# A change to a kernel

A Trainium2 kernel in raw Bass. Each change is traced through the code before it is run; then its result is given, and at the end why.

## The inputs

The reference program's inputs, by name, type and shape:

~~~text
L0_attn_x: float32 [8, 512, 128]
L0_attn_Wq: float32 [128, 128]
L0_attn_bq: float32 [128]
L0_attn_Wk: float32 [128, 128]
L0_attn_bk: float32 [128]
L0_attn_Wv: float32 [128, 128]
L0_attn_bv: float32 [128]
L0_attn_Wo: float32 [128, 128]
L0_attn_bo: float32 [128]
L0_attn_Wpk: float32 [128, 128]
L0_attn_bpk: float32 [128]
L0_attn_Wpq: float32 [128, 128]
L0_attn_bpq: float32 [128]
L0_attn_rel_emb: float32 [128, 128]
L0_ffn_W_r: float32 [128, 128]
L0_ffn_W_k: float32 [128, 128]
L0_ffn_W_v: float32 [128, 128]
L0_ffn_mu_r: float32 [128]
L0_ffn_mu_k: float32 [128]
L1_attn_Wq: float32 [128, 128]
L1_attn_Wk: float32 [128, 128]
L1_attn_Wv: float32 [128, 128]
L1_attn_u: float32 [16, 8]
L1_attn_v: float32 [16, 8]
L1_attn_Wo: float32 [128, 128]
L1_attn_bo: float32 [128]
L1_ffn_w1_w: float32 [512, 128]
L1_ffn_w1_s: float32 [512]
L1_ffn_w2_w: float32 [512, 128]
L1_ffn_w2_s: float32 [512]
L1_ffn_h1_w: float32 [512, 512]
L1_ffn_h1_s: float32 [512]
L1_ffn_h2_w: float32 [512, 512]
L1_ffn_h2_s: float32 [512]
L1_ffn_w3_w: float32 [128, 512]
L1_ffn_w3_s: float32 [128]
~~~

## The kernel

This version passes the check below. Parts that the changes do not touch are left out, as marked.

~~~python
from contextlib import ExitStack
import concourse.bass as bass
from concourse import mybir
F32 = mybir.dt.float32
BF16 = mybir.dt.bfloat16
U32 = mybir.dt.uint32
ALU = mybir.AluOpType
ACT = mybir.ActivationFunctionType
AX = mybir.AxisListType
B, T, C = 8, 512, 128
H = 16
DH = C // H
NT = T // 128
NHEAD = B * H
SPAN = 64
REL = 2 * SPAN
HID = 512
KH = HID // 128
EPS = 1e-5
Q_PART = [0, 0, 0, 1, 1, 2]
K_PART = [0, 1, 2, 0, 1, 0]
NTERM = len(Q_PART)
SR = NTERM * DH
R0 = SR + 3
R1 = 2 * SR
KHI, KLO, QLO, QHI = range(4)
GROUP = 4
NG = NHEAD // GROUP
UNROLL = 8
SCORE_AHEAD = 6
CORR_AHEAD, KEY_AHEAD, LOAD_AHEAD = 4, 6, 7
PITCH_A = SPAN + T + SPAN
PITCH_B = 3 * REL
WIN = 2 * REL
VC = DH + 1
VW = 32
BASE = 32
SCALE = {0: (3 * DH) ** -0.5, 1: DH ** -0.5}
def build(nc, t):
    top = ExitStack()
    with top:
        sems, held = {}, ExitStack()
        def sem(name):
            if name not in sems:
                sems[name] = held.enter_context(nc.semaphore(name))
            return sems[name]
        def start_phase():
            with nc.Block() as block:
                @block.sync
                def _(sp):
                    for handle in sems.values():
                        sp.sem_inc(handle, BASE)
        def end_phase():
            with nc.Block() as block:
                @block.sync
                def _(sp):
                    for handle in sems.values():
                        sp.sem_clear(handle)
            held.close()
            sems.clear()
        bank = [top.enter_context(nc.psum_tensor(f"bank{i}", [128, 512], F32)) for i in range(8)]
        def dram(name, shape, dt):
            return nc.dram_tensor(name, shape, dt, kind="Internal").ap()
# ... lines 64 to 70 left out
        def tables_phase():
            with ExitStack() as ctx:
                def sb(name, shape, dt=F32):
                    return ctx.enter_context(nc.sbuf_tensor(name, shape, dt))
# ... lines 75 to 85 left out
                rest, krest = sb("rest", [C, 2, REL]), sb("krest", [H, REL + T])
                ones, zeros = sb("ones", [SR, T], BF16), sb("zeros", [128, T], BF16)
                zf = sb("zf", [128, 3 * REL])
                bias = sb("bias", [C, 4])
# ... lines 90 to 93 left out
                with nc.Block() as block:
                    @block.sync
                    def _(sp):
# ... lines 97 to 112 left out
                        for i in range(3):
                            sp.dma_start(table[:, SR + i, 0:REL], kparts[i][:, 0:REL]).then_inc(s_out, 16)
                            sp.dma_start(table[:, SR + i, REL:2 * REL], zeros[0:H, 0:REL]).then_inc(s_out, 16)
                        for b in range(B):
                            own = slice(b * H, b * H + H)
                            sp.dma_start(stack[0][own, SR:R0, KLO, :], ones[:, :]).then_inc(s_out, 16)
                            sp.dma_start(stack[0][own, SR:R0, KHI, :], ones[:, :]).then_inc(s_out, 16)
                            sp.dma_start(stack[0][own, SR:R0, QLO, :], zeros[0:SR, :]).then_inc(s_out, 16)
                            for i in range(3):
                                sp.dma_start(stack[0][own, SR + i, QHI, :], kparts[i][:, REL:REL + T]).then_inc(s_out, 16)
                        n_out = 4 * (2 + 2 * NT) + 2 * NTERM + 6 + 6 * B
                        sp.wait_ge(s_out, BASE + 16 * n_out)
                    @block.tensor
                    def _(pe):
                        pe.wait_ge(s_in, BASE + 16 * 8)
                        pe.matmul(bank[0][:, 0:REL], wpk[:, :], relt[:, :], start=True, stop=True).then_inc(s_ps, 1)
                        pe.matmul(bank[1][:, 0:REL], wpq[:, :], relt[:, :], start=True, stop=True).then_inc(s_ps, 1)
                        pe.wait_ge(s_e, BASE + 4)
                        pe.matmul(bank[2][0:H, 0:REL + 1], negblock[:, :], e[:, :], start=True, stop=True).then_inc(s_kps, 1)
                    @block.scalar
                    def _(act):
                        act.wait_ge(s_in, BASE + 16 * 8)
                        nc.scalar.activation(sc[:, 0:1], cols[:, 0:1], ACT.Identity, scale=SCALE[0]).then_inc(s_col, 1)
                        nc.scalar.activation(sc[:, 1:2], cols[:, 3:4], ACT.Identity, scale=SCALE[0]).then_inc(s_col, 1)
                        act.wait_ge(s_ps, BASE + 2)
                        nc.scalar.activation(pk[:, :], bank[0][:, 0:REL], ACT.Identity, bias=cols[:, 2:3]).then_inc(s_pk, 1)
                        act.wait_ge(s_col, BASE + 2)
                        nc.scalar.activation(pq[:, :], bank[1][:, 0:REL], ACT.Identity, bias=sc[:, 1:2], scale=SCALE[0]).then_inc(s_pk, 1)
                    @block.vector
                    def _(v):
# ... lines 143 to 146 left out
                        v.wait_ge(s_pk, BASE + 2)
                        v.tensor_tensor(bias[:, QLO:QLO + 1], sc[:, 0:1], pq[:, 0:1], ALU.add).then_inc(s_d, 1)
                        v.tensor_tensor(bias[:, QHI:QHI + 1], sc[:, 0:1], pq[:, last:REL], ALU.add).then_inc(s_d, 1)
                        v.tensor_tensor(bias[:, KLO:KLO + 1], cols[:, 1:2], pk[:, 0:1], ALU.add).then_inc(s_d, 1)
                        v.tensor_tensor(bias[:, KHI:KHI + 1], cols[:, 1:2], pk[:, last:REL], ALU.add).then_inc(s_d, 1)
                        v.tensor_scalar(d[:, 0, :], pq[:, :], pq[:, 0:1], None, ALU.subtract).then_inc(s_d, 1)
# ... lines 153 to 180 left out
                part = [sb(f"part{i}", [C, 4, T], BF16) for i in range(3)]
                left = sb("left", [C, 4, T])
                vt = sb("vt", [128, H, NT, VC])
                n_out = 2 * NTERM + 1
# ... lines 185 to 189 left out
                with nc.Block() as block:
                    @block.sync
                    def _(sp):
# ... lines 193 to 195 left out
                        with sp.Fori(0, B) as b:
# ... lines 197 to 204 left out
                            for j in range(NTERM):
                                rows = slice(DH * j, DH * j + DH)
                                sp.dma_start(stack[0][own, rows, KHI:KLO + 1, :], part[K_PART[j]][:, KHI:KLO + 1, :]).then_inc(p_out, 16)
                                sp.dma_start(stack[0][own, rows, QLO:QHI + 1, :], part[Q_PART[j]][:, QLO:QHI + 1, :]).then_inc(p_out, 16)
                            sp.wait_ge(p_v, BASE + b + 1)
                            sp.sem_inc(held_off, 1)
# ... lines 211 to 214 left out
                    def _(pe):
                        pe.wait_ge(w_in, BASE + 16 * 4)
                        with pe.Fori(0, B) as b:
                            pe.wait_ge(x_in, BASE + 16 * b + 16)
                            pe.wait_ge(p_full, BASE + b)
                            pe.wait_ge(p_v, BASE + b)
                            pe.matmul(bank[0][:, :], wq[:, :], xt[:, :], start=True, stop=True).then_inc(p_ps, 1)
                            pe.matmul(bank[1][:, :], wk[:, :], xt[:, :], start=True, stop=True).then_inc(p_ps, 1)
                            for n in range(NT):
                                last = pe.matmul(bank[2][:, n * 128:(n + 1) * 128], xt[:, n * 128:(n + 1) * 128], wv[:, :],
                                                 start=True, stop=True)
                            last.then_inc(v_ps, 1)
                    @block.scalar
                    def _(act):
                        with act.Fori(0, B) as b:
                            act.wait_ge(p_ps, BASE + 2 * b + 2)
                            act.wait_ge(p_lo, BASE + b)
                            for arr, src, scale in ((QLO, 0, SCALE[0]), (QHI, 0, SCALE[0]), (KLO, 1, 1.0), (KHI, 1, 1.0)):
                                last = nc.scalar.activation(full[:, arr, :], bank[src][:, :], ACT.Identity,
                                                            bias=bias[:, arr:arr + 1], scale=scale)
                            last.then_inc(p_full, 1)
                            act.wait_ge(p_full, BASE + b + 1)
                            act.wait_ge(p_out, BASE + 16 * n_out * b)
                            nc.scalar.copy(part[0][:, :, :], full[:, :, :]).then_inc(p_hi, 1)
                    @block.vector
                    def _(v):
# ... lines 241 to 243 left out
                        with v.Fori(0, B) as b:
# ... lines 245 to 251 left out
                            v.wait_ge(p_hi, BASE + b + 1)
                            v.tensor_tensor(left[:, :, :], full[:, :, :], part[0][:, :, :], ALU.subtract).then_inc(p_rest, 1)
                            v.wait_ge(p_rest, BASE + b + 1)
                            v.tensor_copy(part[1][:, :, :], left[:, :, :]).then_inc(p_mid, 1)
                            v.wait_ge(p_mid, BASE + b + 1)
                            v.tensor_tensor(part[2][:, :, :], left[:, :, :], part[1][:, :, :], ALU.subtract).then_inc(p_lo, 1)
        def attention_phase(layer):
            rel = layer == 0
            with ExitStack() as ctx:
                def sb(name, shape, dt=F32):
                    return ctx.enter_context(nc.sbuf_tensor(f"a{layer}_{name}", shape, dt))
                def s(name):
                    return sem(f"a{layer}_{name}")
                rows = R0 if rel else R1
                stk = [sb(f"stk{i}", [rows, 4, T], BF16) for i in range(UNROLL)]
                vs = sb("vs", [128, GROUP * NT * VC + VW - VC])
                prob = [sb(f"prob{i}", [128, NT, T]) for i in range(2)]
                probt = [sb(f"probt{i}", [128, NT, T]) for i in range(GROUP)]
                negmax = [sb(f"negmax{i}", [128, NT]) for i in range(2)]
                ident = sb("ident", [128, 128])
                mask = sb("mask", [128, 128], U32)
                outs = sb("outs", [128, T])
                if rel:
                    tab = [sb(f"tab{i}", [R0, 2 * REL], BF16) for i in range(UNROLL)]
                    keyside = [sb(f"keyside{i}", [128, T]) for i in range(2)]
                    sheared = [sb(f"sheared{i}", [128, T]) for i in range(4)]
                    corr = [sb(f"corr{i}", [128, NT, REL]) for i in range(2)]
                    band = [sb(f"band{i}", [128, NT, WIN]) for i in range(2)]
                score = bank[0:4]
                other, rbank, tbank, cbank = bank[4:8]
                s_const, s_pad, held_off = s("const"), s("pad"), s("held_off")
                stk_in = [s(f"stk_in{i}") for i in range(UNROLL)]
                v_in = s("v_in")
                score_mm, fixed, mid_fixed, added, maxed, exped = (s(n) for n in ("score_mm", "fixed", "mid_fixed", "added", "maxed", "exped"))
                turned, copied, pv_mm, out_copied, out_written = (s(n) for n in ("turned", "copied", "pv_mm", "out_copied", "out_written"))
                if rel:
                    key_mm, key_copied, a_written, corr_mm, corr_copied, b_written = (
                        s(n) for n in ("key_mm", "key_copied", "a_written", "corr_mm", "corr_copied", "b_written"))
                    sheared_in = [s(f"sheared_in{i}") for i in range(4)]
                    band_in = [s(f"band_in{i}") for i in range(2)]
                poskey_in = s("poskey_in")
                class Head:
                    def __init__(self, i, at):
                        self.i, self.slot = i + at // UNROLL, at % UNROLL
                        self.n = UNROLL * i + at
                    def use(self, ring):
                        return (UNROLL // ring) * self.i + self.slot // ring
                def cut(n):
                    return min(T, 128 * n + (REL + SPAN if rel else 128))
                def fix_cols(n):
                    a = 128 * n + (SPAN if rel else 0)
                    return a, min(T, a + 128)
                def mid_cols(n):
                    return 128 * n + 1, min(T, 128 * n + 129)
                def win_cols(n):
                    a, e = 128 * n - SPAN, 128 * n - SPAN + WIN
                    return max(a, 0), min(e, T), max(a, 0) - a
                def hold(q, event, value):
                    q.wait_ge(event, BASE + value)
                    q.sem_inc(held_off, 1)
                per_stk = 32
                def head_load(sp, h):
                    j = h.slot
                    if rel:
                        sp.dma_start(stk[j][:, :, :], stack[0][h.n]).then_inc(stk_in[j], 16)
                        sp.dma_start(tab[j][:, :], table[h.n % H]).then_inc(stk_in[j], 16)
                    else:
                        sp.dma_start(stk[j][0:SR, KLO:QHI + 1, :], stack[1][h.n, 0:SR]).then_inc(stk_in[j], 16)
                        sp.dma_start(stk[j][SR:R1, QLO:QHI + 1, :], stack[1][h.n, SR:R1, 1:3, :]).then_inc(stk_in[j], 16)
                def shear_a_write(sp, h):
                    hold(sp, key_copied, h.n + 1)
                    sp.dma_start(shear_a[h.slot % 4, :, SPAN:SPAN + T], keyside[h.slot % 2][:, :]).then_inc(a_written, 16)
                def shear_a_read(sp, h):
                    hold(sp, a_written, 16 * (h.n + 1))
                    skew = bass.AP(shear_a.tensor, (h.slot % 4) * 128 * PITCH_A, [[PITCH_A + 1, 128], [1, T]])
                    sp.dma_start(sheared[h.slot % 4][:, :], skew).then_inc(sheared_in[h.slot % 4], 16)
                def shear_b_write(sp, h):
                    hold(sp, corr_copied, h.n + 1)
                    dst = shear_b[h.slot % 4].rearrange("(n p) c -> p n c", p=128)[:, :, REL:2 * REL]
                    sp.dma_start(dst, corr[h.slot % 2][:, :, :]).then_inc(b_written, 16)
                def shear_b_read(sp, h):
                    hold(sp, b_written, 16 * (h.n + 1))
                    skew = bass.AP(shear_b.tensor, (h.slot % 4) * T * PITCH_B + REL,
                                   [[PITCH_B - 1, 128], [128 * PITCH_B, NT], [1, WIN]])
                    sp.dma_start(band[h.slot % 2][:, :, :], skew).then_inc(band_in[h.slot % 2], 16)
                def sync_step(sp, i, j, left):
                    n = UNROLL * i + j
                    if rel and left > CORR_AHEAD:
                        shear_a_write(sp, Head(i, j + CORR_AHEAD + 1))
                    if rel and left > 1:
                        hold(sp, added, 4 * (n + 1))
                        shear_b_read(sp, Head(i, j + 2))
                    if rel and left > 2:
                        shear_b_write(sp, Head(i, j + 3))
                    if left > LOAD_AHEAD - 1:
                        hold(sp, maxed, 4 * n)
                        head_load(sp, Head(i, j + LOAD_AHEAD))
                    if rel and left > CORR_AHEAD:
                        shear_a_read(sp, Head(i, j + CORR_AHEAD + 1))
                start_phase()
                with nc.Block() as block:
                    @block.sync
                    def _(sp):
                        if rel:
                            head_load(sp, Head(0, 0))
                        sp.dma_start(vs[:, 0:GROUP * NT * VC], values[0]).then_inc(v_in, 16)
                        sp.dma_start(ident[:, :], t["ident"]).then_inc(s_const, 16)
                        sp.dma_start(mask[:, :], t[f"mask{layer}"]).then_inc(s_const, 16)
                        if not rel:
                            for i in range(UNROLL):
                                for j in range(NTERM):
                                    sp.dma_start(stk[i][SR + DH * j:SR + DH * j + DH, KLO, :],
                                                 t["poskey"][K_PART[j]]).then_inc(poskey_in, 16)
                        for j in range(1 if rel else 0, LOAD_AHEAD):
                            head_load(sp, Head(0, j))
                        if rel:
                            for j in range(4):
                                shear_a_write(sp, Head(0, j))
                                shear_a_read(sp, Head(0, j))
                            shear_b_write(sp, Head(0, 0))
                            shear_a_write(sp, Head(0, 4))
                            shear_a_read(sp, Head(0, 4))
                            shear_b_read(sp, Head(0, 0))
                            shear_b_write(sp, Head(0, 1))
                            shear_b_read(sp, Head(0, 1))
                            shear_b_write(sp, Head(0, 2))
                        with sp.Fori(0, NHEAD // UNROLL - 1) as i:
                            for j in range(UNROLL):
                                sync_step(sp, i, j, NHEAD)
                        for j in range(UNROLL):
                            sync_step(sp, NHEAD // UNROLL - 1, j, UNROLL - 1 - j)
                        sp.wait_ge(out_written, BASE + 16 * NG)
                    def score_tile(pe, h, n):
                        tile, k = 4 * h.n + n, stk[h.slot]
                        q = slice(128 * n, 128 * n + 128)
                        c = cut(n)
                        if n == 0:
                            pe.wait_ge(stk_in[h.slot], BASE + per_stk * (h.i + 1))
                        pe.wait_ge(exped, BASE + tile - 3)
                        lo = SR if rel else R1
                        pe.matmul(score[n][:, 0:c], k[0:lo, QLO, q], k[0:lo, KLO, 0:c], start=True, stop=True)
                        khi = KHI if rel else KLO
                        if c < T:
                            pe.matmul(score[n][:, c:T], k[:, QHI, q], k[:, khi, c:T], start=True, stop=True)
                        pe.wait_ge(fixed, BASE + tile)
                        if not rel:
                            pe.wait_ge(mid_fixed, BASE + tile)
                        a, e = fix_cols(n)
                        last = pe.matmul(other[:, 0:e - a], k[:, QHI, q], k[:, khi, a:e], start=True, stop=True)
                        if not rel:
                            a, e = mid_cols(n)
                            last = pe.matmul(other[:, 128:128 + e - a], k[0:SR, QLO, q], k[0:SR, KLO, a:e],
                                             start=True, stop=True)
                        last.then_inc(score_mm, 1)
                    def turn(pe, h, k):
                        if k == 0:
                            pe.wait_ge(exped, BASE + 4 * h.n + 4)
                        pe.wait_ge(copied, BASE + 4 * h.n + k)
                        for n in range(NT):
                            last = pe.transpose(tbank[:, n * 128:(n + 1) * 128], prob[h.slot % 2][:, n, k * 128:(k + 1) * 128], ident[:, :])
                        last.then_inc(turned, 1)
                    def weigh(pe, h, k):
                        if k == 0:
                            pe.wait_ge(v_in, BASE + 16 * (h.use(GROUP) + 1))
                            pe.wait_ge(out_copied, BASE + h.use(GROUP))
                        pe.wait_ge(copied, BASE + 4 * h.n + k + 1)
                        for j in range(GROUP):
                            at = VC * (NT * j + k)
                            pe.matmul(cbank[32 * j:32 * j + VW, :], vs[:, at:at + VW], probt[j][:, k, :],
                                      start=(k == 0), stop=(k == NT - 1)).then_inc(pv_mm, 1)
                    def key_side(pe, h, corrs):
                        pe.wait_ge(stk_in[h.slot], BASE + per_stk * (h.i + 1))
                        pe.wait_ge(key_copied, BASE + h.n)
                        pe.wait_ge(corr_copied, BASE + corrs)
                        pe.matmul(rbank[:, :], tab[h.slot][:, 0:REL], stk[h.slot][:, KLO, :], start=True, stop=True).then_inc(key_mm, 1)
                    def correction(pe, h, keys):
                        pe.wait_ge(sheared_in[h.slot % 4], BASE + 16 * (h.use(4) + 1))
                        pe.wait_ge(key_copied, BASE + keys)
                        pe.wait_ge(corr_copied, BASE + h.n)
                        for n in range(NT):
                            q = slice(128 * n, 128 * n + 128)
                            pe.matmul(rbank[:, q], sheared[h.slot % 4][:, q], ident[:, :], start=True, stop=False)
                            last = pe.matmul(rbank[:, q], stk[h.slot][0:SR, QLO, q], tab[h.slot][0:SR, REL:2 * REL], start=False, stop=True)
                        last.then_inc(corr_mm, 1)
                    def ahead(i, j, k, tiles):
                        return Head(i, j + (k + tiles) // NT), (k + tiles) % NT
                    def tensor_step(pe, i, j, left):
                        own = Head(i, j)
                        for k in range(NT):
                            if left >= (k + SCORE_AHEAD) // NT:
                                score_tile(pe, *ahead(i, j, k, SCORE_AHEAD))
                            turn(pe, own, k)
                            if k and j % GROUP == GROUP - 1:
                                weigh(pe, own, k - 1)
                            if rel and k == 1 and left >= KEY_AHEAD:
                                key_side(pe, Head(i, j + KEY_AHEAD), own.n + CORR_AHEAD)
                        if rel and left >= CORR_AHEAD:
                            keys = own.n + KEY_AHEAD + 1 if left >= KEY_AHEAD else NHEAD
                            correction(pe, Head(i, j + CORR_AHEAD), keys)
                        if j % GROUP == GROUP - 1:
                            weigh(pe, own, NT - 1)
                    @block.tensor
                    def _(pe):
                        pe.wait_ge(s_const, BASE + 32)
                        if not rel:
                            pe.wait_ge(poskey_in, BASE + 16 * UNROLL * NTERM)
                        if rel:
                            for j in range(KEY_AHEAD):
                                key_side(pe, Head(0, j), 0)
                            for j in range(CORR_AHEAD):
                                correction(pe, Head(0, j), KEY_AHEAD)
                        for n in range(SCORE_AHEAD):
                            score_tile(pe, *ahead(0, 0, 0, n))
                        pe.wait_ge(s_pad, BASE + 1)
                        with pe.Fori(0, NHEAD // UNROLL - 1) as i:
                            for j in range(UNROLL):
                                tensor_step(pe, i, j, NHEAD)
                        for j in range(UNROLL):
                            tensor_step(pe, NHEAD // UNROLL - 1, j, UNROLL - 1 - j)
                    def fix(v, h, n):
                        tile = 4 * h.n + n
                        v.wait_ge(score_mm, BASE + tile + 1)
                        a, e = fix_cols(n)
                        v.sem_inc(held_off, 1)
                        v.copy_predicated(score[n][:, a:e], mask[:, 0:e - a], other[:, 0:e - a]).then_inc(fixed, 1)
                        v.wait_ge(fixed, BASE + tile + 1)
                        if rel:
                            if n == 0:
                                v.wait_ge(band_in[h.slot % 2], BASE + 16 * (h.use(2) + 1))
                            a, e, w = win_cols(n)
                            v.tensor_tensor(score[n][:, a:e], score[n][:, a:e], band[h.slot % 2][:, n, w:w + e - a], ALU.add).then_inc(added, 1)
                            v.wait_ge(added, BASE + tile + 1)
                        else:
                            a, e = mid_cols(n)
                            v.sem_inc(held_off, 1)
                            v.copy_predicated(score[n][:, a:e], ident[:, 0:e - a].bitcast(U32), other[:, 128:128 + e - a]).then_inc(mid_fixed, 1)
                            v.wait_ge(mid_fixed, BASE + tile + 1)
                        if n == 0:
                            v.wait_ge(exped, BASE + 4 * (h.n - 1))
                        v.tensor_reduce(negmax[h.slot % 2][:, n:n + 1], score[n][:, :], AX.X, ALU.max, negate=True).then_inc(maxed, 1)
                    def key_out(v, h):
                        v.wait_ge(key_mm, BASE + h.n + 1)
                        v.wait_ge(a_written, BASE + 16 * (h.n - 1))
                        v.tensor_copy(keyside[h.slot % 2][:, :], rbank[:, :]).then_inc(key_copied, 1)
                    @block.vector
                    def _(v):
                        v.memset(vs[:, GROUP * NT * VC:], 0.0).then_inc(s_pad, 1)
                        v.wait_ge(s_const, BASE + 32)
                        if rel:
                            for j in range(KEY_AHEAD):
                                key_out(v, Head(0, j))
                        for n in range(SCORE_AHEAD):
                            fix(v, *ahead(0, 0, 0, n))
                        def vector_step(i, j, left):
                            for k in range(NT):
                                if left >= (k + SCORE_AHEAD) // NT:
                                    fix(v, *ahead(i, j, k, SCORE_AHEAD))
                                if rel and k == 1 and left >= KEY_AHEAD:
                                    key_out(v, Head(i, j + KEY_AHEAD))
                        with v.Fori(0, NHEAD // UNROLL - 1) as i:
                            for j in range(UNROLL):
                                vector_step(i, j, NHEAD)
                        for j in range(UNROLL):
                            vector_step(NHEAD // UNROLL - 1, j, UNROLL - 1 - j)
                    def exp_tile(act, h, n):
                        act.wait_ge(maxed, BASE + 4 * h.n + n + 1)
                        if n == 0:
                            act.wait_ge(turned, BASE + 4 * (h.n - 1))
                        nc.scalar.activation(prob[h.slot % 2][:, n, :], score[n][:, :], ACT.Exp,
                                             bias=negmax[h.slot % 2][:, n:n + 1]).then_inc(exped, 1)
                    def copy_turned(act, h, k):
                        act.wait_ge(turned, BASE + 4 * h.n + k + 1)
                        act.wait_ge(pv_mm, BASE + 16 * h.use(GROUP))
                        nc.scalar.copy(probt[h.slot % GROUP][:, k, :], tbank[:, :]).then_inc(copied, 1)
                    def corr_out(act, h):
                        act.wait_ge(corr_mm, BASE + h.n + 1)
                        act.wait_ge(b_written, BASE + 16 * (h.n - 1))
                        nc.scalar.copy(corr[h.slot % 2][:, :, :], rbank[:, :].rearrange("p (n r) -> p n r", n=NT)).then_inc(corr_copied, 1)
                    @block.scalar
                    def _(act):
                        if rel:
                            for j in range(CORR_AHEAD):
                                corr_out(act, Head(0, j))
                        for n in range(SCORE_AHEAD - 1):
                            exp_tile(act, *ahead(0, 0, 0, n))
                        def scalar_step(i, j, left):
                            own = Head(i, j)
                            for k in range(NT):
                                copy_turned(act, own, k)
                                if left >= (k + SCORE_AHEAD - 1) // NT:
                                    exp_tile(act, *ahead(i, j, k, SCORE_AHEAD - 1))
                            if rel and left >= CORR_AHEAD:
                                corr_out(act, Head(i, j + CORR_AHEAD))
                            if j % GROUP == GROUP - 1:
                                g = own.use(GROUP)
                                hold(act, pv_mm, 16 * (g + 1))
                                if left:
                                    act.dma_start(vs[:, 0:GROUP * NT * VC], values[g + 1]).then_inc(v_in, 16)
                                act.wait_ge(out_written, BASE + 16 * g)
                                nc.scalar.copy(outs[:, :], cbank[:, :]).then_inc(out_copied, 1)
                                hold(act, out_copied, g + 1)
                                act.dma_start(heads_out[bass.ts(g, GROUP)], outs[:, :]).then_inc(out_written, 16)
                        with act.Fori(0, NHEAD // UNROLL - 1) as i:
                            for j in range(UNROLL):
                                scalar_step(i, j, NHEAD)
                        for j in range(UNROLL):
                            scalar_step(NHEAD // UNROLL - 1, j, UNROLL - 1 - j)
        def dense_phase(layer):
            first = layer == 0
            with ExitStack() as ctx:
                def sb(name, shape, dt=F32):
                    return ctx.enter_context(nc.sbuf_tensor(f"d{layer}_{name}", shape, dt))
                def s(name):
                    return sem(f"d{layer}_{name}")
                loads = []
                def const(name, shape, src, dt=F32):
                    tile = sb(name, shape, dt)
                    loads.append((tile, src))
                    return tile
                ident = const("ident", [128, 128], t["ident"])
                wo = const("wo", [C, C], t["WoT"] if first else t["Wo"])
                bo = const("bo", [128, C], (t["bo"] if first else t["bo1"]).partition_broadcast(128))
                if first:
                    w_r, w_k, w_v = (const(n, [C, C], t[n]) for n in ("W_rT", "W_kT", "W_vT"))
# ... lines 576 to 587 left out
                    rot = sb("rot", [C, 4, T])
                    left = sb("left", [C, 4, T])
                    part = [sb(f"part{i}", [C, 4 * T + 2], BF16) for i in range(3)]
                    vt = sb("vt", [128, H, NT, VC])
                else:
                    w1, w2 = (const(n, [C, HID], t[n]) for n in ("w1T", "w2T"))
                    h1, h2 = (const(n, [128, KH, HID], t[n].rearrange("(k p) o -> p k o", p=128)) for n in ("h1T", "h2T"))
# ... lines 595 to 602 left out
                stats, mv = sb("stats", [128, NT, 6]), sb("mv", [128, NT, 2])
                veps, rstd, half = sb("veps", [128, NT]), sb("rstd", [128, NT]), sb("half", [128, NT])
                drop = sb("drop", [128, NT, C])
                c_in, ready, held_off = s("c_in"), s("ready"), s("held_off")
                e = {n: s(n) for n in (
                    "x_in", "head_in", "recip", "normed", "out_mm", "biased", "summed",
                    "st1", "mv1", "ve1", "rs1", "x1", "tr1", "xt1", "f_stored",
                    "st2", "mv2", "ve2", "rs2", "x2", "gated", "added")}
                if first:
                    e |= {n: s(n) for n in ("delta", "mixed", "k_mm", "r_mm", "kr", "kact", "sig", "kv_mm", "tr2", "xt2",
                                            "qk_mm", "v_mm", "qk", "r1", "r2", "rot", "hi", "left", "mid", "lo", "vt", "written")}
                else:
                    e |= {n: s(n) for n in ("w1_mm", "w2_mm", "silu", "ha", "h1_mm", "hb", "h2_mm", "hc", "o_mm")}
                def norm_vector(v, b, src, dst, i):
# ... lines 617 to 628 left out
                def norm_pool(p, b, i):
                    p.wait_ge(e[f"mv{i}"], BASE + b + 1)
                    p.sem_inc(held_off, 1)
                    p.tensor_scalar(veps[:, :], mv[:, :, 1], EPS, None, ALU.add).then_inc(e[f"ve{i}"], 1)
                    p.wait_ge(e[f"ve{i}"], BASE + b + 1)
                    p.tensor_tensor(rstd[:, :], veps[:, :], half[:, :], ALU.pow).then_inc(e[f"rs{i}"], 1)
                def flip(pe, dst, src, event):
                    for n in range(NT):
                        last = pe.transpose(dst[:, n * 128:(n + 1) * 128], src[:, n, :], ident[:, :])
                    last.then_inc(event, 1)
                def by_token(pe, dst, src, w, event):
                    for n in range(NT):
                        last = pe.matmul(dst[:, n * 128:(n + 1) * 128], src[:, n * 128:(n + 1) * 128], w, start=True, stop=True)
                    last.then_inc(event, 1)
                n_written = 5 * NTERM + 1
                uvs_in, fill = s("uvs_in"), s("fill")
                start_phase()
                with nc.Block() as block:
                    @block.sync
                    def _(sp):
                        for tile, src in loads:
                            dst = tile[:, :] if len(tile.shape) == 2 else tile[:, :, :]
                            sp.dma_start(dst, src).then_inc(c_in, 16)
                        with sp.Fori(0, B) as b:
# ... lines 653 to 659 left out
                            sp.dma_start(sums[:, :], rep).then_inc(e["head_in"], 16)
                            old = t["x"][b] if first else resid[b]
                            sp.dma_start(xin[:, :, :], old.rearrange("(n p) c -> p n c", p=128)).then_inc(e["x_in"], 16)
                            sp.wait_ge(e["x2"], BASE + b + 1)
# ... lines 664 to 685 left out
                    def _(pe):
                        pe.wait_ge(c_in, BASE + 16 * len(loads))
                        with pe.Fori(0, B) as b:
                            pe.wait_ge(e["normed"], BASE + b + 1)
# ... lines 690 to 695 left out
                            if first:
                                flip(pe, bank[1], x1, e["tr1"])
                                pe.wait_ge(e["mixed"], BASE + b + 1)
                                pe.matmul(bank[2][:, :], w_k[:, :], xk[:, :], start=True, stop=True).then_inc(e["k_mm"], 1)
                                pe.wait_ge(e["vt"], BASE + b)
                                by_token(pe, bank[3], xr, w_r[:, :], e["r_mm"])
# ... lines 702 to 707 left out
                                pe.matmul(bank[0][:, :], wq[:, :], xt2[:, :], start=True, stop=True)
                                pe.matmul(bank[1][:, :], wqs[:, :], xt2[:, :], start=True, stop=True).then_inc(e["qk_mm"], 1)
                                by_token(pe, bank[3], xt2, wv[:, :], e["v_mm"])
                            else:
                                flip(pe, bank[7], x1, e["tr1"])
                                pe.wait_ge(e["xt1"], BASE + b + 1)
                                for m in range(KH):
                                    col = slice(128 * m, 128 * m + 128)
                                    pe.matmul(bank[m][:, :], w1[:, col], xt1[:, 1:1 + T], start=True, stop=True).then_inc(e["w1_mm"], 1)
                                    pe.matmul(bank[4 + m][:, :], w2[:, col], xt1[:, 1:1 + T], start=True, stop=True).then_inc(e["w2_mm"], 1)
                                pe.wait_ge(e["ha"], BASE + KH * b + KH)
                                for m in range(KH):
# ... lines 720 to 736 left out
                    def _(p):
                        p.memset(half[:, :], -0.5).then_inc(ready, 1)
                        p.wait_ge(ready, BASE + 1)
                        with p.Fori(0, B) as b:
                            norm_pool(p, b, 1)
                            norm_pool(p, b, 2)
                            if first:
                                p.wait_ge(e["qk"], BASE + b + 1)
                                p.tensor_tensor(rot[:, 1, :], qv[:, 1, :], trig[:, 1, :], ALU.mult)
                                p.tensor_tensor(rot[:, 3, :], qv[:, 1, :], trig[:, 3, :], ALU.mult).then_inc(e["r1"], 1)
                    @block.scalar
                    def _(act):
                        act.wait_ge(c_in, BASE + 16 * len(loads))
                        if first:
                            nc.scalar.activation(uvs[:, :], uv[:, :], ACT.Identity, scale=SCALE[1]).then_inc(uvs_in, 1)
                            act.wait_ge(uvs_in, BASE + 1)
                        with act.Fori(0, B) as b:
                            act.wait_ge(e["tr1"], BASE + b + 1)
                            nc.scalar.copy(xt1[:, 1:1 + T], bank[1 if first else 7][:, :]).then_inc(e["xt1"], 1)
                            if first:
                                act.wait_ge(e["r_mm"], BASE + b + 1)
# ... lines 758 to 784 left out
                    def _(v):
                        if first:
# ... lines 787 to 790 left out
                            v.wait_ge(fill, BASE + 5)
                        v.wait_ge(c_in, BASE + 16 * len(loads))
                        with v.Fori(0, B) as b:
                            v.wait_ge(e["head_in"], BASE + 32 * b + 32)
# ... lines 795 to 831 left out
                            v.wait_ge(e["gated"], BASE + b + 1)
                            v.tensor_tensor(pre[:, :, :], drop[:, :, :], x1[:, :, :], ALU.add).then_inc(e["added"], 1)
                            v.wait_ge(e["added"], BASE + b + 1)
                            v.wait_ge(e["f_stored"], BASE + 16 * b)
                            norm_vector(v, b, pre, x2, 2)
                            if first:
# ... lines 838 to 852 left out
                                lf = left[:, :, :].rearrange("p a t -> p (a t)")
                                v.tensor_tensor(lf, flat, part[0][:, 0:4 * T], ALU.subtract).then_inc(e["left"], 1)
                                v.wait_ge(e["left"], BASE + b + 1)
                                v.tensor_copy(part[1][:, 0:4 * T], lf).then_inc(e["mid"], 1)
                                v.wait_ge(e["mid"], BASE + b + 1)
# ... lines 858 to 867 left out
def _tables(np):
# ... lines 869 to 876 left out
    left = key.copy()
# ... lines 878 to 881 left out
        left = left - (r << 16).astype(np.uint32).view(np.float32)
    p, c = np.arange(128)[:, None], np.arange(128)[None, :]
    block = -(np.arange(C)[:, None] // DH == np.arange(H)[None, :]).astype(np.float32)
    return {
        "ident": np.eye(128, dtype=np.float32), "mask0": (c >= p).astype(np.uint32), "mask1": (c >= p + 2).astype(np.uint32),
        "negblock": block, "trig": np.ascontiguousarray(np.tile(trig, (H, 1, 1)).astype(np.float32)),
        "poskey": np.stack(bits),
    }
def kernel(**inputs):
# ... lines 891 to 896 left out
    def tr(x):
        return np.ascontiguousarray(x.T)
    def col(x):
        return np.ascontiguousarray(x.reshape(C, 1))
# ... lines 901 to 919 left out
    for n, v in arrays.items():
        dt = BF16 if n == "poskey" else mybir.dt.from_np(v.dtype)
        if n == "poskey":
            t[n] = nc.dram_tensor("in_" + n, v.shape, mybir.dt.uint16, kind="ExternalInput").ap().bitcast(BF16)
        else:
            t[n] = nc.dram_tensor("in_" + n, v.shape, dt, kind="ExternalInput").ap()
    t["out"] = nc.dram_tensor("out_0", (B, T, C), F32, kind="ExternalOutput").ap()
# ... lines 927 to 930 left out
~~~

## The check

Each version is built for the chip and then run in the instruction-level simulator with its race detector on. The run must end, and the outputs must be finite and agree with the reference within bounds. A version can fail by a data race, a semaphore race, a deadlock, NaN or inf, wrong values, a read of memory that it has not written, or a refusal by the build. The simulator fills memory that was never written with NaN and refuses most reads of bytes that still belong to an earlier tile. The race detector takes semaphore waits and drains, with what follows from them, as order. Queue order serves between TensorE's matmuls and transposes, except in the row-tile case below; on another engine it does not order a compute instruction's write after an earlier compute instruction's read, whatever the distance. It also counts as data races, when nothing orders them, two engines on one PSUM bank and 32-partition quadrant, reads included; two matmuls from different row tiles of one tiling mode into one bank and quadrant; and two Pool instructions in which different Q7 cores both read or both write the same 16 partitions, the cores being counted from each operand's start partition. A wait on an engine's compute instruction covers its earlier compute instructions. Most reads of SBUF or PSUM bytes last written under another tensor's name are refused, padding included.

## Change 1, to the kernel above

~~~diff
--- before.py
+++ after.py
@@ -27,7 +27,7 @@
 GROUP = 4
 NG = NHEAD // GROUP
 UNROLL = 8
-SCORE_AHEAD = 6
+SCORE_AHEAD, EXP_AHEAD = 6, 5
 CORR_AHEAD, KEY_AHEAD, LOAD_AHEAD = 4, 6, 7
 PITCH_A = SPAN + T + SPAN
 PITCH_B = 3 * REL
@@ -303,6 +303,8 @@
                     return a, min(T, a + 128)
                 def mid_cols(n):
                     return 128 * n + 1, min(T, 128 * n + 129)
+                def half(n):
+                    return 256 * (n % 2)
                 def win_cols(n):
                     a, e = 128 * n - SPAN, 128 * n - SPAN + WIN
                     return max(a, 0), min(e, T), max(a, 0) - a
@@ -393,14 +395,14 @@
                         khi = KHI if rel else KLO
                         if c < T:
                             pe.matmul(score[n][:, c:T], k[:, QHI, q], k[:, khi, c:T], start=True, stop=True)
-                        pe.wait_ge(fixed, BASE + tile)
+                        pe.wait_ge(fixed, BASE + tile - 1)
                         if not rel:
-                            pe.wait_ge(mid_fixed, BASE + tile)
+                            pe.wait_ge(mid_fixed, BASE + tile - 1)
                         a, e = fix_cols(n)
-                        last = pe.matmul(other[:, 0:e - a], k[:, QHI, q], k[:, khi, a:e], start=True, stop=True)
+                        last = pe.matmul(other[:, half(n):half(n) + e - a], k[:, QHI, q], k[:, khi, a:e], start=True, stop=True)
                         if not rel:
                             a, e = mid_cols(n)
-                            last = pe.matmul(other[:, 128:128 + e - a], k[0:SR, QLO, q], k[0:SR, KLO, a:e],
+                            last = pe.matmul(other[:, half(n) + 128:half(n) + 128 + e - a], k[0:SR, QLO, q], k[0:SR, KLO, a:e],
                                              start=True, stop=True)
                         last.then_inc(score_mm, 1)
                     def turn(pe, h, k):
@@ -468,24 +470,25 @@
                                 tensor_step(pe, i, j, NHEAD)
                         for j in range(UNROLL):
                             tensor_step(pe, NHEAD // UNROLL - 1, j, UNROLL - 1 - j)
-                    def fix(v, h, n):
-                        tile = 4 * h.n + n
-                        v.wait_ge(score_mm, BASE + tile + 1)
+                    def mix(v, h, n):
+                        v.wait_ge(score_mm, BASE + 4 * h.n + n + 1)
                         a, e = fix_cols(n)
                         v.sem_inc(held_off, 1)
-                        v.copy_predicated(score[n][:, a:e], mask[:, 0:e - a], other[:, 0:e - a]).then_inc(fixed, 1)
-                        v.wait_ge(fixed, BASE + tile + 1)
+                        v.copy_predicated(score[n][:, a:e], mask[:, 0:e - a], other[:, half(n):half(n) + e - a]).then_inc(fixed, 1)
+                    def finish(v, h, n):
+                        v.wait_ge(fixed, BASE + 4 * h.n + n + 1)
                         if rel:
                             if n == 0:
                                 v.wait_ge(band_in[h.slot % 2], BASE + 16 * (h.use(2) + 1))
                             a, e, w = win_cols(n)
                             v.tensor_tensor(score[n][:, a:e], score[n][:, a:e], band[h.slot % 2][:, n, w:w + e - a], ALU.add).then_inc(added, 1)
-                            v.wait_ge(added, BASE + tile + 1)
                         else:
                             a, e = mid_cols(n)
                             v.sem_inc(held_off, 1)
-                            v.copy_predicated(score[n][:, a:e], ident[:, 0:e - a].bitcast(U32), other[:, 128:128 + e - a]).then_inc(mid_fixed, 1)
-                            v.wait_ge(mid_fixed, BASE + tile + 1)
+                            v.copy_predicated(score[n][:, a:e], ident[:, 0:e - a].bitcast(U32),
+                                              other[:, half(n) + 128:half(n) + 128 + e - a]).then_inc(mid_fixed, 1)
+                    def row_max(v, h, n):
+                        v.wait_ge(added if rel else mid_fixed, BASE + 4 * h.n + n + 1)
                         if n == 0:
                             v.wait_ge(exped, BASE + 4 * (h.n - 1))
                         v.tensor_reduce(negmax[h.slot % 2][:, n:n + 1], score[n][:, :], AX.X, ALU.max, negate=True).then_inc(maxed, 1)
@@ -501,11 +504,18 @@
                             for j in range(KEY_AHEAD):
                                 key_out(v, Head(0, j))
                         for n in range(SCORE_AHEAD):
-                            fix(v, *ahead(0, 0, 0, n))
+                            mix(v, *ahead(0, 0, 0, n))
+                            if n:
+                                row_max(v, *ahead(0, 0, 0, n - 1))
+                            finish(v, *ahead(0, 0, 0, n))
                         def vector_step(i, j, left):
                             for k in range(NT):
                                 if left >= (k + SCORE_AHEAD) // NT:
-                                    fix(v, *ahead(i, j, k, SCORE_AHEAD))
+                                    mix(v, *ahead(i, j, k, SCORE_AHEAD))
+                                if left >= (k + SCORE_AHEAD - 1) // NT:
+                                    row_max(v, *ahead(i, j, k, SCORE_AHEAD - 1))
+                                if left >= (k + SCORE_AHEAD) // NT:
+                                    finish(v, *ahead(i, j, k, SCORE_AHEAD))
                                 if rel and k == 1 and left >= KEY_AHEAD:
                                     key_out(v, Head(i, j + KEY_AHEAD))
                         with v.Fori(0, NHEAD // UNROLL - 1) as i:
@@ -532,14 +542,14 @@
                         if rel:
                             for j in range(CORR_AHEAD):
                                 corr_out(act, Head(0, j))
-                        for n in range(SCORE_AHEAD - 1):
+                        for n in range(EXP_AHEAD):
                             exp_tile(act, *ahead(0, 0, 0, n))
                         def scalar_step(i, j, left):
                             own = Head(i, j)
                             for k in range(NT):
                                 copy_turned(act, own, k)
-                                if left >= (k + SCORE_AHEAD - 1) // NT:
-                                    exp_tile(act, *ahead(i, j, k, SCORE_AHEAD - 1))
+                                if left >= (k + EXP_AHEAD) // NT:
+                                    exp_tile(act, *ahead(i, j, k, EXP_AHEAD))
                             if rel and left >= CORR_AHEAD:
                                 corr_out(act, Head(i, j + CORR_AHEAD))
                             if j % GROUP == GROUP - 1:
~~~

### Trace

1. The diff, hunk by hunk.
   - Constants: `EXP_AHEAD` is 5, named beside `SCORE_AHEAD` 6.
   - `half(n)`: column offset 0 or 256 inside `other` (bank 4).
   - `score_tile`: the waits on `fixed` and `mid_fixed` drop from tile to tile - 1; the matmuls into `other` move to `half(n)`.
   - `fix` becomes `mix`, `finish` and `row_max`; the vector waits after `added`/`mid_fixed` move into `row_max`.
   - Vector prologue and `vector_step`: order mix(t), row_max(t-1), finish(t).
   - Scalar engine: `SCORE_AHEAD - 1` becomes `EXP_AHEAD`.

2. Constants and scalar hunks. `SCORE_AHEAD - 1` was 5 and `EXP_AHEAD` is 5, so `range(EXP_AHEAD)` and `(k + EXP_AHEAD) // NT` give the same trips. No change of behaviour here.

3. Shapes of the halves. With n odd the offset is 256. In layer 0 the fix columns are at most 128 wide (n = 3: a = 448, e = 512, width 64), so the write is 256:384. In layer 1 the mid part goes to `half(n) + 128`, at most 384:512 (n = 3: a = 385, e = 512, width 127). All of it lies inside 512 fp32 columns of one bank. Each matmul has `start=True, stop=True`, so nothing accumulates in the bank, and clearing the bank's `has_written` bits by one half's matmul leaves the other half's data in place. The operands are legal.

4. Who writes what `mix` reads? `other[:, half(n):half(n) + e - a]` has the same extent as the matmul of the same tile, and `score_mm` is waited at tile + 1. Both sides use the same n. The read is of written bytes.

5. Reuse of one half. Tile t writes the half last used by tile t - 2, as NT is 4 and n alternates parity across heads (n = 3 then n = 0). The PE wait is `fixed >= BASE + t - 1`, meaning mixes 0..t-2 are done, t - 2 included. For layer 1 `mid_fixed >= BASE + t - 1` likewise covers mid copy t - 2. At t = 0 the target is 31, passed at BASE = 32; t = 1 has target 32, also passed. By bytes, the double buffer is closed.

6. The two halves still lie in one bank. Does PE's write to one half meet VectorE's read of the other? The first trips in layer 0:
   - t = 0: PE writes `score[0]`, then `other[:, 0:128]`, and `score_mm` becomes 33.
   - VectorE mix(0) waits `score_mm >= 33`, then reads `other[:, 0:128]` and writes `score[0]`, and on completion `fixed` becomes 33.
   - t = 1: PE waits `exped >= BASE + 1 - 3 = 30`, passed; it writes `score[1]`; it waits `fixed >= BASE + 0 = 32`, passed with nothing from mix(0); it writes `other[:, 256:384]`.

   Mix(0) and the t = 1 matmul into `other` both follow the t = 0 matmul, and neither waits on the other. Both cover partitions 0-127, all four quadrants of bank 4. The Trainium skill's page on PSUM states that two engines on the same bank and quadrant at once collide even at disjoint columns, so the 256-column split gives no protection.

7. Does another wait order the pair? Candidates for PE before `other` of tile t to know mix(t-1) is complete:
   - `stk_in` at n = 0: comes from SP loads. `head_load` holds on `maxed >= 4n` of the head it runs under, 7 heads before the one it loads, hence long before t - 1.
   - `exped >= t - 3`: implies exps 0..t-4, whose chain goes through row_max(t-4), which follows mix(t-3) in the new vector order. It reaches mix(t-3), not mix(t-1).
   - `turn` between score tiles: for t = 4h + k + 6 the turn before it waits `copied >= 4h + k - 1`. That covers the copy of k - 2 and scalar work before it, exps up to 4h + k + 2 = t - 4. The k = 0 wait `exped >= 4h + 4` implies exp 4h + 3; the next tile is t = 4h + 7, so again t - 4.
   - `key_side` waits `key_copied >= h.n`, at k = 1 under head own, with h = own + 6. The previous key_out (head own + 5) ran in the vector step of head own - 1 after finish of tile 4(own - 1) + 7 = 4own + 3. The next tile is 4own + 8, so nothing there.
   - `weigh` waits on `copied`, `v_in`, `out_copied`: scalar and DMA events, no later than the above.

   In the first trips, t = 1 to 5, none of these lies between the tiles except `stk_in` at t = 4. The old wait `fixed >= BASE + tile` was the one that ordered the pair. Middle trip: t = 46 waits fixed 77, covering mixes 0..44, while mix(45) may be reading. Last trip: t = 511 waits for mixes up to 509. In layer 1 the mid copy of t - 1 in finish(t-1) is exposed in the same way.

   The pair is unordered for every t >= 1.

8. Does the new vector order deadlock? Mix(t) needs `score_mm` t + 1; PE tile t needs exps up to t - 4, so row_max(t-4), which VectorE issues before mix(t-2). Turn of head h at k = 0 needs exp 4h + 3, so row_max(4h+3), issued after mix(4h+4); PE has already issued tile 4h + 6. `shear_b_read` holds `added >= 4(n+1)` for head n + 2, and finish of its first tile follows finish of 4n + 3. No cycle appears.

9. Trips of row_max. The prologue does 0..4; step k does 4h + k + 5. At left = 1, mix runs for k = 0, 1 (offsets 6, 7) and row_max for k = 0, 1, 2 (5, 6, 7). At left = 0 neither runs, since (0 + 5) // 4 = 1. All 512 maxima are taken once.

10. Waits moved. `row_max` waits `added` (or `mid_fixed`) t + 1 before reading `score[n]`, and finish waits `fixed` t + 1, so VectorE's own write-then-read on the score banks stays ordered. `negmax` keeps its `exped` wait at n = 0. `finish(t)` reads `score[n]` while PE may write `score[n+1]`, another bank. This place is sound.

11. Weighing. Values would come out as intended by bytes, and nothing refuses the build or hangs. The outstanding fault is in step 6: PE writes one half of bank 4 while VectorE's `copy_predicated` reads the other half, with no wait between them, from tile 1 of layer 0 onward. The race detector goes by ordering and counts the shared bank and quadrant, so it does not depend on timing. The forecast is a data race by PSUM bank conflict on `other`.

Verdict before the run: it fails with a data race (chance of passing: 3 in 100).

### Result

The version failed with a data race.

~~~text
PsumBankConflict: PSUM bank conflict (core 0): DVE READ(bank4) and the earlier PE WRITE(bank4) both use PSUM bank 4, partitions 0-31, and nothing orders them: the earlier instruction is PE instruction #95 and engine DVE is only synchronized with PE instructions through #92.
Prior Instruction I-1172 :  PE Matmult wait:S[a0_fixed]>=32 out=[dt.float32@bank4_set+256:[[512, 128], [1, 128]]] in=[dt.bfloat16@a0_stk0_set+192:[[2048, 51], [1, 128]], dt.bfloat16@a0_stk0_set+1664:[[2048, 51], [1, 128]]] start_tensor_calc=True stop_tensor_calc=True tile_size=(64, 128) tile_position=(0, 0)  update:S[a0_score_mm]++1
Current Instruction I-2348 : DVE CopyPredicated out=[dt.float32@bank0_set+64:[[512, 128], [1, 128]]] in=[dt.uint32@a0_mask_set:[[128, 128], [1, 128]], dt.float32@bank4_set:[[512, 128], [1, 128]]]  update:S[a0_fixed]++1
~~~

## Why change 1 failed

Another version passed the same check. Against the failing version (the hunks that bear on the fault; one other is left out):

~~~diff
--- before.py
+++ after.py
@@ -278,7 +278,8 @@
                     corr = [sb(f"corr{i}", [128, NT, REL]) for i in range(2)]
                     band = [sb(f"band{i}", [128, NT, WIN]) for i in range(2)]
                 score = bank[0:4]
-                other, rbank, tbank, cbank = bank[4:8]
+                rbank, tbank, cbank = bank[5:8]
+                other = bank[4:5] if rel else bank[4:6]
                 s_const, s_pad, held_off = s("const"), s("pad"), s("held_off")
                 stk_in = [s(f"stk_in{i}") for i in range(UNROLL)]
                 v_in = s("v_in")
@@ -395,14 +394,13 @@
                         khi = KHI if rel else KLO
                         if c < T:
                             pe.matmul(score[n][:, c:T], k[:, QHI, q], k[:, khi, c:T], start=True, stop=True)
-                        pe.wait_ge(fixed, BASE + tile - 1)
-                        if not rel:
-                            pe.wait_ge(mid_fixed, BASE + tile - 1)
+                        oth = other[n % len(other)]
+                        pe.wait_ge(fixed if rel else mid_fixed, BASE + tile + 1 - len(other))
                         a, e = fix_cols(n)
-                        last = pe.matmul(other[:, half(n):half(n) + e - a], k[:, QHI, q], k[:, khi, a:e], start=True, stop=True)
+                        last = pe.matmul(oth[:, 0:e - a], k[:, QHI, q], k[:, khi, a:e], start=True, stop=True)
                         if not rel:
                             a, e = mid_cols(n)
-                            last = pe.matmul(other[:, half(n) + 128:half(n) + 128 + e - a], k[0:SR, QLO, q], k[0:SR, KLO, a:e],
+                            last = pe.matmul(oth[:, 128:128 + e - a], k[0:SR, QLO, q], k[0:SR, KLO, a:e],
                                              start=True, stop=True)
                         last.then_inc(score_mm, 1)
                     def turn(pe, h, k):
@@ -474,7 +472,7 @@
                         v.wait_ge(score_mm, BASE + 4 * h.n + n + 1)
                         a, e = fix_cols(n)
                         v.sem_inc(held_off, 1)
-                        v.copy_predicated(score[n][:, a:e], mask[:, 0:e - a], other[:, half(n):half(n) + e - a]).then_inc(fixed, 1)
+                        v.copy_predicated(score[n][:, a:e], mask[:, 0:e - a], other[n % len(other)][:, 0:e - a]).then_inc(fixed, 1)
                     def finish(v, h, n):
                         v.wait_ge(fixed, BASE + 4 * h.n + n + 1)
                         if rel:
@@ -486,7 +484,7 @@
                             a, e = mid_cols(n)
                             v.sem_inc(held_off, 1)
                             v.copy_predicated(score[n][:, a:e], ident[:, 0:e - a].bitcast(U32),
-                                              other[:, half(n) + 128:half(n) + 128 + e - a]).then_inc(mid_fixed, 1)
+                                              other[n % len(other)][:, 128:128 + e - a]).then_inc(mid_fixed, 1)
                     def row_max(v, h, n):
                         v.wait_ge(added if rel else mid_fixed, BASE + 4 * h.n + n + 1)
                         if n == 0:
~~~

`half(n)` gives tiles of alternate parity separate columns of `other`, but both halves stay in bank 4. The wait before the matmul into `other` was loosened to `pe.wait_ge(fixed, BASE + tile - 1)`.

Tile 1 thus waits for 32, the printed `a0_fixed>=32`. BASE alone meets it, so mix(0) need not have run. PE #95 writes columns 256:384 while I-2348, the `copy_predicated` of tile 0, reads columns from 0 and writes `bank0` from 64. VectorE is synchronized with PE only through #92, likely the last matmul of tile 0, since tile 1 adds three.

The deciding rule is in the check and the Trainium skill's PSUM page: two engines conflict per bank and 32-partition quadrant, disjoint columns included. The original `fixed >= BASE + tile` protected these lines.

The repair cures it. Layer 0 has `other = bank[4:5]`, so `BASE + tile + 1 - len(other)` is `BASE + tile` again. Layer 1 gets `bank[4:6]`, its `rbank` being unused, so a lag of two tiles alternates real banks; there `mid_fixed` also covers `fixed`, because `finish` waits on it first.

A chip would be exposed too: the skill reports collision errors, and mostly wrong reads, for a TensorE write against a VectorE read at disjoint columns when the two overlap in time. This version was not run on a chip.

The trace in hindsight. The forecast was right, by the right cause. Step 6 decided it, and step 7 searched for another order.

Two statements in step 7 are false. It calls the `weigh` waits "no later than the above", but the closing `weigh(pe, own, NT - 1)` waits `copied` 4h + 4, which covers exp 4h + 7; the next tile is 4h + 10, so it reaches t - 3, hence mix(t-2). It also says none of the listed waits lies between the first tiles "except `stk_in` at t = 4"; the `exped` target is 33 at t = 4 and 34 at t = 5, reaching t - 4. Neither reaches mix(t-1). Its list also leaves out the waits in `correction`.

The message settles the pair at tile 1; it does not test layer 1 or the no-deadlock reading of step 8.

To carry over. When a PSUM buffer is split to let TensorE run further ahead of VectorE, check that the parts lie in different banks or quadrants before loosening the wait; disjoint columns of one bank do not suffice.
